# A change to a kernel

A Trainium2 kernel in Tile for eight cores. Each change is traced through the code before it is run; then its result is given, and at the end why.

## The inputs

From the reference program:

~~~python
kernel_name = 'mk_seq_preln_d1_jaxref_r8_c281ae'
~~~

The reference program's inputs, by name, type and shape, before any split over the cores:

~~~text
L0_attn_hidden_states: bfloat16 [16, 512, 128]
L0_attn_Wq: bfloat16 [128, 128]
L0_attn_bq: bfloat16 [128]
L0_attn_Wk: bfloat16 [128, 128]
L0_attn_bk: bfloat16 [128]
L0_attn_Wv: bfloat16 [128, 128]
L0_attn_bv: bfloat16 [128]
L0_attn_Wo: bfloat16 [128, 128]
L0_attn_bo: bfloat16 [128]
L0_attn_rel_bias: bfloat16 [32, 16]
L0_ffn_W1: bfloat16 [8, 128, 512]
L0_ffn_b1: bfloat16 [8, 512]
L0_ffn_W2: bfloat16 [8, 512, 128]
L0_ffn_b2: bfloat16 [8, 128]
L0_ffn_Wg: bfloat16 [128, 8]
L0_ffn_bg: bfloat16 [8]
~~~

## The kernel

This version passes the check below. Lines that stand in the diff are not repeated here, as marked.

~~~python
import ml_dtypes
import numpy as np
from concourse import mybir
F32 = mybir.dt.float32
BF16 = mybir.dt.bfloat16
I32 = mybir.dt.int32
U32 = mybir.dt.uint32
ALU = mybir.AluOpType
ACT = mybir.ActivationFunctionType
P = 128
NB = 2
S = 512
D = 128
H = 16
HD = 8
E = 8
F = 512
KT = 4
G = 4
NBUCK = 32
BW = 188
WLEN = 320
# ... lines 23 to 28 stand in the diff
X = "L0_ffn_"
def input_shard_spec():
    return {"L0_attn_hidden_states": (("core_a", "core_b", "hbm"), None, None)}
def constants():
    ident = np.eye(P, dtype=np.float32)
    row = np.arange(P) % 32
    pos = np.arange(S)
    mk = np.zeros((P, S), np.float32)
    mq = np.zeros((P, S), np.float32)
    mk[row < 8] = 1.0
    mq[row < 8] = 1.0
    for m in range(3):
        for base in (8, 11):
# ... lines 42 to 48 stand in the diff
    cols[:, 2] = row == 14
    cols[:, 3] = (row >= 8) & (row < 14)
    onehot = np.zeros((P, WLEN), np.float32)
    for xx in range(WLEN):
        rp = max(xx - 127, 0)
        bk = max(i for i in range(NBUCK) if BUCKET_START[i] <= rp)
        onehot[bk, xx] += 1.0
# ... lines 56 to 62 stand in the diff
    x_in = ins[W + "hidden_states"]
    v, sc, pe, gp = nc.vector, nc.scalar, nc.tensor, nc.gpsimd
    cnp = constants()
    ctab = nc.inline_tensor(cnp, name="consts")
    from contextlib import ExitStack
    with ExitStack() as st:
        cp = st.enter_context(tc.sbuf_pool(name="cp", bufs=1))
        wk = st.enter_context(tc.sbuf_pool(name="wk", bufs=2))
# ... lines 71 to 163 stand in the diff
            y = wk.tile([P, n], F32, name="y" + nm)
# ... lines 165 to 171 stand in the diff
            return y
        def layernorm(src, dst, nm):
            st6 = wk.tile([P, KT, 6], F32, name="st" + nm)
            mv = wk.tile([P, KT, 2], F32, name="mv" + nm)
            for t in range(KT):
                v.bn_stats(out=st6[:, t, :], in_=src[:, t, :])
                v.bn_aggr(out=mv[:, t, :], in_=st6[:, t, :])
            y = rstd_of(mv[:, :, 1], KT, nm)
            for t in range(KT):
                v.tensor_scalar(out=dst[:, t, :], in0=src[:, t, :], scalar1=mv[:, t, 0:1], scalar2=y[:, t:t + 1],
                                op0=ALU.subtract, op1=ALU.mult)
        def transpose4(src, dst, add):
            tp = small.tile([P, KT, P], BF16, name="sm")
            for t in range(KT):
                pe.transpose(tp[:, t, :], src[:, t, :], ident)
            flat = tp[:].rearrange("p t q -> p (t q)")
            if add:
                v.tensor_scalar(out=dst, in0=flat, scalar1=add, scalar2=None, op0=ALU.add)
            else:
                v.tensor_copy(out=dst, in_=flat)
# ... lines 192 to 280 stand in the diff
            lg = wk.tile([P, KT, E], F32, name="lg")
            v.tensor_tensor(out=lg[:], in0=ps[:], in1=gconst[:].unsqueeze(1).to_broadcast([P, KT, E]), op=ALU.add)
            mx = wk.tile([P, KT, 8], F32, name="mx")
# ... lines 284 to 306 stand in the diff
            for t in range(KT):
                pe.transpose(tp[:, t, :], cbb[:, t, :], ident)
            cbT = wk.tile([E, KT, P], BF16, name="cbT")
            v.tensor_copy(out=cbT[:], in_=tp[:])
            ps2 = small.tile([P, KT, D], F32, name="sm")
            for t in range(KT):
# ... lines 313 to 412 stand in the diff
def rev(t, first, n):
    import concourse.bass as bass
    base = t[:, first * P + P - 1:first * P + P]
    ap = [list(base.ap[0])] + ([[P, n]] if n > 1 else []) + [[-1, P]]
    return bass.AP(tensor=base.tensor, offset=base.offset, ap=ap)
def bc(vec):
    return vec[:].unsqueeze(0).to_broadcast([P, vec.shape[0]])
def toep_ap(t, n):
    import concourse.bass as bass
    base = t[:, 0:n]
    return bass.AP(tensor=base.tensor, offset=base.offset, ap=[[1, P], [WLEN, H], [1, n]])
~~~

## The check

Each version is built for the chip and then run in the instruction-level simulator with its race detector on. The run must end, and the outputs must be finite and agree with the reference within bounds. A version can fail by a data race, a semaphore race, a deadlock, NaN or inf, wrong values, a read of memory that it has not written, or a refusal by the build. The simulator fills memory that was never written with NaN and refuses most reads of bytes that still belong to an earlier tile. Tile gives a tile its slot at its first write; tiles of one tag take their slots in the order in which the code first writes them, while other ready work may be reordered; a deadlock over slots is found when the kernel is built.

## Change 1, to the kernel above

~~~diff
--- before.py
+++ after.py
@@ -23,6 +23,7 @@
 BUCKET_START = [0, 1, 2, 3, 4, 5, 6, 7, 8, 9, 10, 11, 12, 13, 14, 15, 16, 18, 20, 21, 23, 25, 27, 30,
                 32, 35, 39, 42, 46, 50, 54, 59]
 KROWS = 15
+CW = P + 8 + WLEN + 2 * KT * E
 SCALE = float(1.0 / np.sqrt(HD))
 EPS = 1e-5
 W = "L0_attn_"
@@ -42,7 +43,6 @@
             mk[row == base + m] = (pos // P == m + 1).astype(np.float32)
             mq[row == base + m] = (pos < P * (m + 1)).astype(np.float32)
     mk[row == 14] = 1.0
-    neg = np.full((P, P), -1.0 / 128, np.float32)
     cols = np.zeros((P, 8), np.float32)
     cols[:, 0] = (row >= 8) & (row < 11)
     cols[:, 1] = (row >= 11) & (row < 14)
@@ -56,7 +56,7 @@
         onehot[NBUCK - 1, xx] -= 1.0
     iota = np.tile(np.arange(E, dtype=np.float32), (P, KT))
     half = np.tile(np.where(np.arange(E) % 2 == 0, 1.0, 0.5), (P, KT))
-    return np.concatenate([ident, mk, mq, neg, cols, onehot, iota, half], axis=1).astype(ml_dtypes.bfloat16)
+    return np.concatenate([ident, cols, onehot, iota, half, mk, mq], axis=1).astype(ml_dtypes.bfloat16)
 def kernel(tc, ins, outs):
     nc = tc.nc
     out = outs[0]
@@ -71,93 +71,106 @@
         big = st.enter_context(tc.psum_pool(name="big", bufs=3))
         small = st.enter_context(tc.psum_pool(name="small", bufs=2))
         dr = st.enter_context(tc.tile_pool(name="dr", bufs=1, space=nc_dram()))
+        cs = cp.tile([P, CW], BF16, name="cs")
+        masks = cp.tile([P, 2 * S], BF16, name="masks")
         x_sb = [cp.tile([P, KT, D], BF16, name=f"x{b}") for b in range(NB)]
-        for b in range(NB):
-            for hf in range(2):
-                eng = nc.sync if hf == 0 else nc.scalar
-                eng.dma_start(out=x_sb[b][:, 2 * hf:2 * hf + 2, :],
-                              in_=x_in[b].rearrange("(t p) d -> p t d", p=P)[:, 2 * hf:2 * hf + 2, :])
-        cs = cp.tile([P, cnp.shape[1]], BF16, name="cs")
-        nc.sync.dma_start(out=cs[:], in_=ctab[:, :])
-        o = 0
-        ident = cs[:, o:o + P]; o += P
-        mk = cs[:, o:o + S]; o += S
-        mq = cs[:, o:o + S]; o += S
-        neg = cs[:, o:o + P]; o += P
-        ccols = cs[:, o:o + 8]; o += 8
-        onehot = cs[0:NBUCK, o:o + WLEN]; o += WLEN
-        iota = cs[:, o:o + KT * E].rearrange("p (t e) -> p t e", e=E); o += KT * E
-        halfm = cs[:, o:o + KT * E].rearrange("p (t e) -> p t e", e=E)
+        x_pm = [cp.tile([P, KT, D], BF16, name=f"xp{b}") for b in range(NB)]
         rb = cp.tile([NBUCK, H], BF16, name="rb")
-        nc.scalar.dma_start(out=rb[:], in_=ins[W + "rel_bias"][:, :])
         wqk = cp.tile([P, 2, D], BF16, name="wqk")
-        nc.sync.dma_start(out=wqk[:, 0, :], in_=ins[W + "Wq"][:, :])
-        nc.scalar.dma_start(out=wqk[:, 1, :], in_=ins[W + "Wk"][:, :])
-        bqk = cp.tile([P, 2, G], BF16, name="bqk")
-        v.memset(bqk[:], 0.0)
-        for t, nm in enumerate(("bq", "bk")):
-            src = ins[W + nm][:].rearrange("(g i j) -> i j g", i=4, j=HD)
-            for i in range(4):
-                (nc.sync if t == 0 else nc.scalar).dma_start(out=bqk[32 * i:32 * i + HD, t, :], in_=src[i])
+        bqk8 = cp.tile([8, 32], BF16, name="bqk8")
         wv = cp.tile([P, D], BF16, name="wv")
-        nc.sync.dma_start(out=wv[:], in_=ins[W + "Wv"][:, :])
         wo = cp.tile([P, D], BF16, name="wo")
-        nc.scalar.dma_start(out=wo[:], in_=ins[W + "Wo"][:, :])
         rows = cp.tile([P, 2, D], BF16, name="rows")
-        nc.sync.dma_start(out=rows[:, 0, :], in_=ins[W + "bv"][:].unsqueeze(0).partition_broadcast(P) if False else bc(ins[W + "bv"]))
-        nc.sync.dma_start(out=rows[:, 1, :], in_=bc(ins[W + "bo"]))
         bgr = cp.tile([P, E], BF16, name="bgr")
-        nc.sync.dma_start(out=bgr[:], in_=bc(ins[X + "bg"]))
         w1 = cp.tile([P, E, F], BF16, name="w1")
         w2 = cp.tile([P, E, KT, D], BF16, name="w2")
-        for q in range(4):
-            nc.sync.dma_start(out=w1[:, 2 * q:2 * q + 2, :],
-                              in_=ins[X + "W1"][2 * q:2 * q + 2].rearrange("e d f -> d e f"))
-            for e in (2 * q, 2 * q + 1):
-                nc.sync.dma_start(out=w2[:, e], in_=ins[X + "W2"][e].rearrange("(t p) d -> p t d", p=P))
         wg = cp.tile([P, E], BF16, name="wg")
-        nc.sync.dma_start(out=wg[:], in_=ins[X + "Wg"][:, :])
         b1 = cp.tile([E, F], BF16, name="b1")
-        nc.sync.dma_start(out=b1[:], in_=ins[X + "b1"][:, :])
         b2 = cp.tile([E, D], BF16, name="b2")
-        nc.sync.dma_start(out=b2[:], in_=ins[X + "b2"][:, :])
+        def load_x(b, hf, eng):
+            eng.dma_start(out=x_sb[b][:, 2 * hf:2 * hf + 2, :],
+                          in_=x_in[b].rearrange("(t p) d -> p t d", p=P)[:, 2 * hf:2 * hf + 2, :])
+        load_x(0, 0, nc.sync)
+        load_x(0, 1, nc.scalar)
+        nc.sync.dma_start(out=cs[:], in_=ctab[:, 0:CW])
+        nc.scalar.dma_start(out=rb[:], in_=ins[W + "rel_bias"][:, :])
+        nc.scalar.dma_start(out=wqk[:, 0, :], in_=ins[W + "Wq"][:, :])
+        nc.scalar.dma_start(out=wqk[:, 1, :], in_=ins[W + "Wk"][:, :])
+        nc.sync.dma_start(out=bqk8[0:4, :], in_=ins[W + "bq"][:].rearrange("(g i) -> g i", g=G))
+        nc.sync.dma_start(out=bqk8[4:8, :], in_=ins[W + "bk"][:].rearrange("(g i) -> g i", g=G))
+        nc.sync.dma_start(out=masks[:], in_=ctab[:, CW:CW + 2 * S])
+        ident = cs[:, 0:P]
+        ccols = cs[:, P:P + 8]
+        onehot = cs[0:NBUCK, P + 8:P + 8 + WLEN]
+        o = P + 8 + WLEN
+        iota = cs[:, o:o + KT * E].rearrange("p (t e) -> p t e", e=E)
+        halfm = cs[:, o + KT * E:o + 2 * KT * E].rearrange("p (t e) -> p t e", e=E)
+        mk = masks[:, 0:S]
+        mq = masks[:, S:2 * S]
         sc.preload_act_table_set("exp_and_others")
         wpad = cp.tile([P, 2, G, P], BF16, name="wpad")
         gp.memset(wpad[:], 0.0)
+        neg = cp.tile([P, P], BF16, name="neg")
+        gp.memset(neg[:], -1.0 / 128)
+        bpad = cp.tile([8, 4, 32], BF16, name="bpad")
+        gp.memset(bpad[:], 0.0)
+        va = [cp.tile([P, KT, H, HD + 1], BF16, name=f"va{b}") for b in range(NB)]
+        for b in range(NB):
+            gp.memset(va[b][:, :, :, HD:HD + 1], 1.0)
+        rbx = cp.tile([NBUCK, G, 4, 32], BF16, name="rbx")
+        gp.tensor_copy(out=rbx[:], in_=rb[:].rearrange("b (g i) -> b g i", g=G).unsqueeze(3).to_broadcast([NBUCK, G, 4, 32]))
         for t in range(2):
             gp.tensor_copy(out=wpad[:, t].rearrange("p g (i r) -> p g i r", r=32)[:, :, :, 0:HD],
                            in_=wqk[:, t].rearrange("p (g i j) -> p g i j", g=G, i=4))
-        wps = small.tile([H, WLEN], F32, name="sm")
-        pe.matmul(wps[:], lhsT=rb[:], rhs=onehot, start=True, stop=True)
-        wexp = cp.tile([H, WLEN], BF16, name="wexp")
-        sc.activation(wexp[:], wps[:], ACT.Exp, scale=8.0)
-        wdr = dr.tile([H, WLEN], BF16, name="wdr")
-        nc.sync.dma_start(out=wdr[:], in_=wexp[:])
+        gp.tensor_copy(out=bpad[:, :, 0:HD], in_=bqk8[:].rearrange("a (i j) -> a i j", j=HD))
         eb = cp.tile([P, H, BW], BF16, name="eb")
-        toep = toep_ap(wdr, BW)
-        for q in range(2):
-            nc.sync.dma_start(out=eb[:, 8 * q:8 * q + 8, :], in_=toep[:, 8 * q:8 * q + 8, :])
-        rbx = cp.tile([NBUCK, G, 4, 32], BF16, name="rbx")
-        v.tensor_copy(out=rbx[:], in_=rb[:].rearrange("b (g i) -> b g i", g=G).unsqueeze(3).to_broadcast([NBUCK, G, 4, 32]))
-        rps = small.tile([P, G, NBUCK], F32, name="sm")
-        for g in range(G):
-            pe.matmul(rps[:, g, :], lhsT=rbx[:, g].rearrange("b i r -> b (i r)"), rhs=ident[0:NBUCK, 0:NBUCK], start=True, stop=True)
         cvec = cp.tile([P, 2, G], F32, name="cvec")
-        cc = cp.tile([P, G], F32, name="cc")
-        cl = cp.tile([P, G], F32, name="cl")
-        chi = cp.tile([P, G], BF16, name="chi")
-        r0 = cp.tile([P, G], F32, name="r0")
-        v.tensor_copy(out=r0[:], in_=rps[:, :, NBUCK - 1])
-        v.tensor_tensor(out=cc[:], in0=rps[:, :, 0], in1=r0[:], op=ALU.subtract)
-        v.tensor_scalar(out=cc[:], in0=cc[:], scalar1=8.0 / SCALE, scalar2=None, op0=ALU.mult)
-        v.tensor_copy(out=chi[:], in_=cc[:])
-        v.tensor_tensor(out=cl[:], in0=cc[:], in1=chi[:], op=ALU.subtract)
-        ccf = cp.tile([P, 8], F32, name="ccf")
-        v.tensor_copy(out=ccf[:], in_=ccols)
-        v.scalar_tensor_tensor(out=cvec[:, 1, :], in0=chi[:], scalar=ccf[:, 0:1], in1=bqk[:, 1, :], op0=ALU.mult, op1=ALU.add)
-        v.scalar_tensor_tensor(out=cvec[:, 1, :], in0=cl[:], scalar=ccf[:, 1:2], in1=cvec[:, 1, :], op0=ALU.mult, op1=ALU.add)
-        v.tensor_scalar(out=cvec[:, 1, :], in0=cvec[:, 1, :], scalar1=ccf[:, 2:3], scalar2=None, op0=ALU.add)
-        v.tensor_scalar(out=cvec[:, 0, :], in0=bqk[:, 0, :], scalar1=ccf[:, 3:4], scalar2=None, op0=ALU.add)
+        def relbias():
+            wps = small.tile([H, WLEN], F32, name="sm")
+            pe.matmul(wps[:], lhsT=rb[:], rhs=onehot, start=True, stop=True)
+            wexp = cp.tile([H, WLEN], BF16, name="wexp")
+            sc.activation(wexp[:], wps[:], ACT.Exp, scale=8.0)
+            wdr = dr.tile([H, WLEN], BF16, name="wdr")
+            nc.scalar.dma_start(out=wdr[:], in_=wexp[:])
+            for q in range(4):
+                (nc.sync if q % 2 else nc.scalar).dma_start(out=eb[:, 4 * q:4 * q + 4, :], in_=toep_ap(wdr, BW)[:, 4 * q:4 * q + 4, :])
+        def columns():
+            rps = small.tile([P, G, NBUCK], F32, name="sm")
+            for g in range(G):
+                pe.matmul(rps[:, g, :], lhsT=rbx[:, g].rearrange("b i r -> b (i r)"), rhs=ident[0:NBUCK, 0:NBUCK], start=True, stop=True)
+            bps = small.tile([P, 2, G], F32, name="sm")
+            pe.matmul(bps[:].rearrange("p t g -> p (t g)"), lhsT=bpad[:].rearrange("a i r -> a (i r)"), rhs=ident[0:8, 0:8], start=True, stop=True)
+            ccf = cp.tile([P, 8], F32, name="ccf")
+            v.tensor_copy(out=ccf[:], in_=ccols)
+            cc = cp.tile([P, G], F32, name="cc")
+            r31 = cp.tile([P, G], F32, name="r31")
+            chi = cp.tile([P, G], BF16, name="chi")
+            cl = cp.tile([P, G], F32, name="cl")
+            v.tensor_scalar(out=r31[:], in0=rps[:, :, NBUCK - 1], scalar1=8.0 / SCALE, scalar2=None, op0=ALU.mult)
+            v.tensor_scalar(out=cvec[:, 0, :], in0=bps[:, 0, :], scalar1=ccf[:, 3:4], scalar2=None, op0=ALU.add)
+            v.scalar_tensor_tensor(out=cc[:], in0=rps[:, :, 0], scalar=8.0 / SCALE, in1=r31[:], op0=ALU.mult, op1=ALU.subtract)
+            v.tensor_scalar(out=cvec[:, 1, :], in0=bps[:, 1, :], scalar1=ccf[:, 2:3], scalar2=None, op0=ALU.add)
+            v.tensor_copy(out=chi[:], in_=cc[:])
+            v.tensor_tensor(out=cl[:], in0=cc[:], in1=chi[:], op=ALU.subtract)
+            v.scalar_tensor_tensor(out=cvec[:, 1, :], in0=chi[:], scalar=ccf[:, 0:1], in1=cvec[:, 1, :], op0=ALU.mult, op1=ALU.add)
+            v.scalar_tensor_tensor(out=cvec[:, 1, :], in0=cl[:], scalar=ccf[:, 1:2], in1=cvec[:, 1, :], op0=ALU.mult, op1=ALU.add)
+        def loads2():
+            nc.sync.dma_start(out=wv[:], in_=ins[W + "Wv"][:, :])
+            nc.sync.dma_start(out=rows[:, 0, :], in_=bc(ins[W + "bv"]))
+            load_x(1, 0, nc.sync)
+            load_x(1, 1, nc.sync)
+            nc.sync.dma_start(out=wo[:], in_=ins[W + "Wo"][:, :])
+            for q in range(4):
+                nc.sync.dma_start(out=w1[:, 2 * q:2 * q + 2, :], in_=ins[X + "W1"][2 * q:2 * q + 2].rearrange("e d f -> d e f"))
+            nc.sync.dma_start(out=b1[:], in_=ins[X + "b1"][:, :])
+            nc.sync.dma_start(out=rows[:, 1, :], in_=bc(ins[W + "bo"]))
+            for b in range(NB):
+                nc.sync.dma_start(out=x_pm[b][:], in_=x_in[b].rearrange("(p t) d -> p t d", t=KT))
+            nc.sync.dma_start(out=wg[:], in_=ins[X + "Wg"][:, :])
+            nc.sync.dma_start(out=bgr[:], in_=bc(ins[X + "bg"]))
+            nc.sync.dma_start(out=b2[:], in_=ins[X + "b2"][:, :])
+            for e in (1, 3, 5, 7, 0, 2, 4, 6):
+                nc.sync.dma_start(out=w2[:, e], in_=ins[X + "W2"][e].rearrange("(t p) d -> p t d", p=P))
         def rstd_of(var, n, nm):
             ve = wk.tile([P, n], F32, name="ve" + nm)
             v.tensor_scalar(out=ve[:], in0=var, scalar1=EPS, scalar2=None, op0=ALU.add)
@@ -165,7 +178,7 @@
             t = wk.tile([P, n], F32, name="t" + nm)
             v.tensor_scalar(out=y[:].bitcast(I32), in0=ve[:].bitcast(I32), scalar1=-0.5, scalar2=float(0x5f3759df),
                             op0=ALU.mult, op1=ALU.add)
-            for _ in range(3):
+            for _ in range(2):
                 v.tensor_tensor(out=t[:], in0=y[:], in1=y[:], op=ALU.mult)
                 v.scalar_tensor_tensor(out=t[:], in0=t[:], scalar=-0.5, in1=ve[:], op0=ALU.mult, op1=ALU.mult)
                 v.scalar_tensor_tensor(out=y[:], in0=t[:], scalar=1.5, in1=y[:], op0=ALU.add, op1=ALU.mult)
@@ -192,89 +205,88 @@
         xT = [cp.tile([P, S], BF16, name=f"xT{b}") for b in range(NB)]
         qa = [[cp.tile([P, S], BF16, name=f"qa{b}{g}") for g in range(G)] for b in range(NB)]
         ka = [[cp.tile([P, S], BF16, name=f"ka{b}{g}") for g in range(G)] for b in range(NB)]
-        va = [cp.tile([P, KT, H, HD + 1], BF16, name=f"va{b}") for b in range(NB)]
-        for b in range(NB):
-            gp.memset(va[b][:, :, :, HD:HD + 1], 1.0)
         def ln1(b):
             xh = wk.tile([P, KT, D], BF16, name="xh")
             layernorm(x_sb[b], xh, "a")
             transpose4(xh, xT[b][:], None)
-        def qk(b, g):
-            ps = big.tile([P, 2, S], F32, name="bg")
-            pe.matmul(ps[:, 0, :], lhsT=wpad[:, 0, g, :], rhs=xT[b][:], start=True, stop=True)
-            pe.matmul(ps[:, 1, :], lhsT=wpad[:, 1, g, :], rhs=rev(xT[b], 0, KT), start=True, stop=True)
-            v.scalar_tensor_tensor(out=qa[b][g][:], in0=mq, scalar=cvec[:, 0, g:g + 1], in1=ps[:, 0, :], op0=ALU.mult, op1=ALU.add)
-            v.scalar_tensor_tensor(out=ka[b][g][:], in0=mk, scalar=cvec[:, 1, g:g + 1], in1=ps[:, 1, :], op0=ALU.mult, op1=ALU.add)
+        def qk(b, g, t):
+            ps = small.tile([P, S], F32, name="sm")
+            pe.matmul(ps[:], lhsT=wpad[:, t, g, :], rhs=xT[b][:] if t == 0 else rev(xT[b], 0, KT), start=True, stop=True)
+            dst, m = ((qa, mq), (ka, mk))[t]
+            v.scalar_tensor_tensor(out=dst[b][g][:], in0=m, scalar=cvec[:, t, g:g + 1], in1=ps[:], op0=ALU.mult, op1=ALU.add)
+        xrev = [cp.tile([P, S], BF16, name=f"xr{b}") for b in range(NB)]
+        def vrev(b):
+            gp.tensor_copy(out=xrev[b][:].rearrange("p (t k) -> p t k", k=P), in_=rev(xT[b], 0, KT))
         def vproj(b):
-            xr = wk.tile([P, S], BF16, name="xr")
-            gp.tensor_copy(out=xr[:].rearrange("p (t k) -> p t k", k=P), in_=rev(xT[b], 0, KT))
             ps = small.tile([P, KT, D], F32, name="sm")
             for t in range(KT):
-                pe.matmul(ps[:, t, :], lhsT=xr[:, t * P:(t + 1) * P], rhs=wv[:], start=True, stop=True)
-            bvb = rows[:, 0, :].rearrange("p (h j) -> p h j", j=HD)
+                pe.matmul(ps[:, t, :], lhsT=xrev[b][:, t * P:(t + 1) * P], rhs=wv[:], start=True, stop=True)
             for t in range(KT):
                 v.tensor_tensor(out=va[b][:, t, :, 0:HD], in0=ps[:, t, :].rearrange("p (h j) -> p h j", j=HD),
-                                in1=bvb, op=ALU.add)
+                                in1=rows[:, 0, :].rearrange("p (h j) -> p h j", j=HD), op=ALU.add)
         ctx = [cp.tile([P, KT, D], BF16, name=f"ctx{b}") for b in range(NB)]
         ptiles = {}
-        def scores(b, g, kt):
-            if kt == 0:
-                ptiles[b, g] = wk.tile([P, KT, 4, S], BF16, name="pt")
+        spsum = {}
+        def score_mm(b, g, kt, pr):
+            if kt == 0 and pr == 0:
+                ptiles[b, g] = wk.tile([P, KT, 4, S], BF16, name="pt", bufs=3)
+            ps = big.tile([P, 2, S], F32, name="bg")
+            spsum[b, g, kt, pr] = ps
+            for j in range(2):
+                i = 2 * pr + j
+                pe.matmul(ps[:, j, :], lhsT=ka[b][g][32 * i:32 * i + KROWS, kt * P:(kt + 1) * P],
+                          rhs=qa[b][g][32 * i:32 * i + KROWS, :], start=True, stop=True)
+        def score_exp(b, g, kt, pr):
             pt = ptiles[b, g]
-            for pr in range(2):
-                ps = big.tile([P, 2, S], F32, name="bg")
-                for j in range(2):
-                    i = 2 * pr + j
-                    pe.matmul(ps[:, j, :], lhsT=ka[b][g][32 * i:32 * i + KROWS, kt * P:(kt + 1) * P],
-                              rhs=qa[b][g][32 * i:32 * i + KROWS, :], start=True, stop=True)
-                sc.activation(pt[:, kt, 2 * pr:2 * pr + 2, :], ps[:], ACT.Exp, scale=SCALE)
-            w = min(BW, S - kt * P)
-            band = pt[:, kt, :, kt * P:kt * P + w]
-            gp.tensor_tensor(out=band, in0=band, in1=eb[:, 4 * g:4 * g + 4, 0:w], op=ALU.mult)
-        def pv(b, g):
-            pt = ptiles.pop((b, g))
-            ps = small.tile([P, KT, 4, HD + 1], F32, name="sm")
-            for qt in range(KT):
-                for i in range(4):
-                    for kt in range(KT):
-                        pe.matmul(ps[:, qt, i, :], lhsT=pt[:, kt, i, qt * P:(qt + 1) * P], rhs=va[b][:, kt, 4 * g + i, :],
-                                  start=(kt == 0), stop=(kt == KT - 1))
-            rec = wk.tile([P, KT, 4, 1], F32, name="rec")
-            v.reciprocal(out=rec[:], in_=ps[:, :, :, HD:HD + 1])
-            v.tensor_tensor(out=ctx[b][:, :, 32 * g:32 * g + 32].rearrange("p t (i j) -> p t i j", j=HD),
-                            in0=ps[:, :, :, 0:HD], in1=rec[:].to_broadcast([P, KT, 4, HD]), op=ALU.mult)
+            sc.activation(pt[:, kt, 2 * pr:2 * pr + 2, :], spsum.pop((b, g, kt, pr))[:], ACT.Exp, scale=SCALE)
+            if pr == 1:
+                w = min(BW, S - kt * P)
+                band = pt[:, kt, :, kt * P:kt * P + w]
+                gp.tensor_tensor(out=band, in0=band, in1=eb[:, 4 * g:4 * g + 4, 0:w], op=ALU.mult)
+        def pv(b, g, qt):
+            pt = ptiles[b, g]
+            ps = small.tile([P, 4, HD + 1], F32, name="sm")
+            for i in range(4):
+                for kt in range(KT):
+                    pe.matmul(ps[:, i, :], lhsT=pt[:, kt, i, qt * P:(qt + 1) * P], rhs=va[b][:, kt, 4 * g + i, :],
+                              start=(kt == 0), stop=(kt == KT - 1))
+            rec = wk.tile([P, 4, 1], F32, name="rec")
+            v.reciprocal(out=rec[:], in_=ps[:, :, HD:HD + 1])
+            v.tensor_tensor(out=ctx[b][:, qt, 32 * g:32 * g + 32].rearrange("p (i j) -> p i j", j=HD),
+                            in0=ps[:, :, 0:HD], in1=rec[:].to_broadcast([P, 4, HD]), op=ALU.mult)
         xb = [cp.tile([P, KT, D], F32, name=f"xb{b}") for b in range(NB)]
-        for b in range(NB):
-            gp.tensor_tensor(out=xb[b][:], in0=x_sb[b][:], in1=rows[:, 1:2, :].to_broadcast([P, KT, D]), op=ALU.add)
         xT2 = [cp.tile([P, S], BF16, name=f"xTT{b}") for b in range(NB)]
         comb = [cp.tile([P, KT, E], F32, name=f"comb{b}") for b in range(NB)]
         combh = [cp.tile([P, KT, E], F32, name=f"combh{b}") for b in range(NB)]
         acc = [cp.tile([P, KT, D], F32, name=f"acc{b}") for b in range(NB)]
         ob = [cp.tile([P, KT, D], BF16, name=f"ob{b}") for b in range(NB)]
         sel = cp.tile([E, E, P], BF16, name="sel")
-        gp.tensor_scalar(out=sel[:], in0=ident[0:E, 0:E].unsqueeze(2).to_broadcast([E, E, P]), scalar1=1.0 / 128, scalar2=None, op0=ALU.mult)
+        gconst = cp.tile([P, E], F32, name="gconst")
+        def pool_consts():
+            gp.tensor_scalar(out=sel[:], in0=ident[0:E, 0:E].unsqueeze(2).to_broadcast([E, E, P]), scalar1=1.0 / 128, scalar2=None, op0=ALU.mult)
+            for b in range(NB):
+                gp.tensor_tensor(out=xb[b][:], in0=x_pm[b][:], in1=rows[:, 1:2, :].to_broadcast([P, KT, D]), op=ALU.add)
         def w1fix(e):
             ps = small.tile([P, F], F32, name="sm")
-            pe.matmul(ps[:], lhsT=neg, rhs=w1[:, e, :], start=True, stop=False)
+            pe.matmul(ps[:], lhsT=neg[:], rhs=w1[:, e, :], start=True, stop=False)
             pe.matmul(ps[:], lhsT=sel[:, e, :], rhs=b1[:], start=False, stop=True)
             v.tensor_tensor(out=w1[:, e, :], in0=w1[:, e, :], in1=ps[:], op=ALU.add)
-        gconst = cp.tile([P, E], F32, name="gconst")
         def gatefix():
             ps = small.tile([P, E], F32, name="sm")
-            pe.matmul(ps[:], lhsT=neg, rhs=wg[:], start=True, stop=True)
+            pe.matmul(ps[:], lhsT=neg[:], rhs=wg[:], start=True, stop=True)
             v.scalar_tensor_tensor(out=gconst[:], in0=ps[:], scalar=128.0, in1=bgr[:], op0=ALU.mult, op1=ALU.add)
-        def post_attn(b):
+        def post1(b):
             cT = wk.tile([P, S], BF16, name="cT")
             transpose4(ctx[b], cT[:], None)
             ps = small.tile([P, KT, D], F32, name="sm")
             for t in range(KT):
-                pe.matmul(ps[:, t, :], lhsT=cT[:, t * P:(t + 1) * P], rhs=wo[:], start=True, stop=True)
-            x1 = acc[b]
-            v.tensor_tensor(out=x1[:], in0=ps[:], in1=xb[b][:], op=ALU.add)
+                pe.matmul(ps[:, t, :], lhsT=cT[:].rearrange("p (q t) -> p t q", t=KT)[:, t, :], rhs=wo[:], start=True, stop=True)
+            v.tensor_tensor(out=acc[b][:], in0=ps[:], in1=xb[b][:], op=ALU.add)
+        def post2(b):
             xh = wk.tile([P, KT, D], BF16, name="xh")
-            layernorm(x1, xh, "b")
+            layernorm(acc[b], xh, "b")
             transpose4(xh, xT2[b][:], 1.0)
-        def gate(b):
+        def gate1(b):
             ps = small.tile([P, KT, E], F32, name="sm")
             for t in range(KT):
                 pe.matmul(ps[:, t, :], lhsT=xT2[b][:, t * P:(t + 1) * P], rhs=wg[:], start=True, stop=True)
@@ -284,23 +296,26 @@
             ix = wk.tile([P, KT, 8], U32, name="ix")
             for t in range(KT):
                 v.max(out=mx[:, t, :], in_=lg[:, t, :])
-                v.max_index(out=ix[:, t, :], in_max=mx[:, t, :], in_values=lg[:, t, :])
-            ixf = wk.tile([P, KT, 2], F32, name="ixf")
-            v.tensor_copy(out=ixf[:], in_=ix[:, :, 0:2])
             df = wk.tile([P, KT], F32, name="df")
             v.tensor_tensor(out=df[:], in0=mx[:, :, 0], in1=mx[:, :, 1], op=ALU.subtract)
             th = wk.tile([P, KT], F32, name="th")
             sc.activation(th[:], df[:], ACT.Tanh, scale=0.5)
+            for t in range(KT):
+                v.max_index(out=ix[:, t, :], in_max=mx[:, t, :], in_values=lg[:, t, :])
+            ixf = wk.tile([P, KT, 2], F32, name="ixf")
+            v.tensor_copy(out=ixf[:], in_=ix[:, :, 0:2])
             ww = wk.tile([P, KT, 2], F32, name="ww")
             v.tensor_scalar(out=ww[:, :, 0], in0=th[:], scalar1=0.5, scalar2=0.5, op0=ALU.mult, op1=ALU.add)
             v.tensor_scalar(out=ww[:, :, 1], in0=th[:], scalar1=-0.5, scalar2=0.5, op0=ALU.mult, op1=ALU.add)
             tmp = wk.tile([P, KT, E], F32, name="tmp")
+            dsts = (comb[b], tmp)
             for k in range(2):
-                dst = comb[b] if k == 0 else tmp
-                v.tensor_tensor(out=dst[:], in0=iota, in1=ixf[:, :, k:k + 1].to_broadcast([P, KT, E]), op=ALU.is_equal)
-                v.tensor_tensor(out=dst[:], in0=dst[:], in1=ww[:, :, k:k + 1].to_broadcast([P, KT, E]), op=ALU.mult)
+                v.tensor_tensor(out=dsts[k][:], in0=iota, in1=ixf[:, :, k:k + 1].to_broadcast([P, KT, E]), op=ALU.is_equal)
+            for k in range(2):
+                v.tensor_tensor(out=dsts[k][:], in0=dsts[k][:], in1=ww[:, :, k:k + 1].to_broadcast([P, KT, E]), op=ALU.mult)
             v.tensor_tensor(out=comb[b][:], in0=comb[b][:], in1=tmp[:], op=ALU.add)
             v.tensor_tensor(out=combh[b][:], in0=comb[b][:], in1=halfm, op=ALU.mult)
+        def gate2(b):
             cbb = wk.tile([P, KT, E], BF16, name="cbb")
             v.tensor_copy(out=cbb[:], in_=comb[b][:])
             tp = small.tile([E, KT, P], BF16, name="sm")
@@ -313,100 +328,140 @@
                 pe.matmul(ps2[:, t, :], lhsT=cbT[:, t, :], rhs=b2[:], start=True, stop=True)
             v.tensor_tensor(out=acc[b][:], in0=acc[b][:], in1=ps2[:], op=ALU.add)
         atile = {}
-        def ffn1(b, e, fp):
-            if fp == 0:
-                atile[b, e] = wk.tile([P, KT, S], BF16, name="at", bufs=3)
-            a = atile[b, e]
-            ps = big.tile([P, 2, S], F32, name="bg")
-            for j in range(2):
-                f = 2 * fp + j
-                pe.matmul(ps[:, j, :], lhsT=w1[:, e, f * P:(f + 1) * P], rhs=xT2[b][:], start=True, stop=True)
-            dst = a[:, 2 * fp:2 * fp + 2, :]
+        hps = {}
+        def ffn_mm(b, t0, nt, e, c):
+            n = 8 // nt
+            if c == 0:
+                atile[b, t0, e] = wk.tile([P, KT, nt * P], BF16, name="at", bufs=4)
+            ps = big.tile([P, n, nt * P], F32, name="bg")
+            hps[b, t0, e, c] = ps
+            for j in range(n):
+                f = n * c + j
+                pe.matmul(ps[:, j, :], lhsT=w1[:, e, f * P:(f + 1) * P], rhs=xT2[b][:, t0 * P:(t0 + nt) * P], start=True, stop=True)
+        def ffn_act(b, t0, nt, e, c):
+            n = 8 // nt
+            a = atile[b, t0, e]
+            ps = hps.pop((b, t0, e, c))
+            dst = a[:, n * c:n * c + n, :]
             if e % 2 == 0:
                 sc.activation(dst, ps[:], ACT.Gelu)
             else:
-                th = wk.tile([P, 2, S], BF16, name="tanh")
+                th = wk.tile([P, n, nt * P], BF16, name="tanh")
                 sc.activation(th[:], ps[:], ACT.Tanh, scale=0.5)
                 v.scalar_tensor_tensor(out=dst, in0=th[:], scalar=1.0, in1=ps[:], op0=ALU.add, op1=ALU.mult)
-        def ffn2(b, e, last):
-            a = atile.pop((b, e))
-            ps = small.tile([P, KT, D], F32, name="sm")
-            for t in range(KT):
+        def ffn_out(b, t0, nt, e, last):
+            a = atile.pop((b, t0, e))
+            ps = small.tile([P, nt, D], F32, name="sm")
+            for t in range(nt):
                 for f in range(KT):
                     pe.matmul(ps[:, t, :], lhsT=a[:, f, t * P:(t + 1) * P], rhs=w2[:, e, f, :], start=(f == 0), stop=(f == KT - 1))
-            for t in range(KT):
-                v.scalar_tensor_tensor(out=(ob if last else acc)[b][:, t, :], in0=ps[:, t, :], scalar=combh[b][:, t, e:e + 1],
-                                       in1=acc[b][:, t, :], op0=ALU.mult, op1=ALU.add)
-        every = [cp.tile([P, 8, KT, D], BF16, name=f"every{b}") for b in range(NB)]
-        def send(b):
-            with tc.collective(replica_groups=[list(range(8))], shared_outs=[every[b][:]], sems=1) as ccx:
+            for t in range(nt):
+                v.scalar_tensor_tensor(out=(ob if last else acc)[b][:, t0 + t, :], in0=ps[:, t, :], scalar=combh[b][:, t0 + t, e:e + 1],
+                                       in1=acc[b][:, t0 + t, :], op0=ALU.mult, op1=ALU.add)
+        every = {}
+        def send(b, t0, nt):
+            ev = cp.tile([P, 8, nt, D], BF16, name=f"every{b}{t0}")
+            with tc.collective(replica_groups=[list(range(8))], shared_outs=[ev[:]], sems=1) as ccx:
                 (recv,) = ccx.sems
-                inc = ccx.remote_dma_broadcast_einops(every[b][:].rearrange("p r t d -> p r (t d)"), ob[b][:].rearrange("p t d -> p (t d)"),
+                inc = ccx.remote_dma_broadcast_einops(ev[:].rearrange("p r t d -> p r (t d)"),
+                                                      ob[b][:, t0:t0 + nt, :].rearrange("p t d -> p (t d)"),
                                                       remote_sem=recv, repeat="R p f -> S p R f")
-                ccx.wait_inc(recv, inc, acquire=[every[b][:]])
-            dst = out[:, :, :].rearrange("(r b) (t p) d -> b p r t d", b=NB, p=P)
-            for r in range(8):
-                (nc.sync if r % 2 else nc.scalar).dma_start(out=dst[b][:, r], in_=every[b][:, r])
-        ln1(0)
-        qk(0, 0)
-        vproj(0)
-        steps = []
-        for g in range(G):
-            for kt in range(KT):
-                scores(0, g, kt)
-                if kt == 0:
-                    if g:
-                        pv(0, g - 1)
-                    if g < 3:
-                        qk(0, g + 1)
-                if g == 1 and kt == 2:
-                    ln1(1)
-                if g == 2 and kt == 1:
-                    gatefix()
-                if g >= 2 and kt >= 0:
-                    w1fix((g - 2) * 4 + kt)
-        qk(1, 0)
-        vproj(1)
-        pieces = []
-        for e in (1, 3, 5, 7):
-            pieces += [lambda e=e: ffn1(0, e, 0), lambda e=e: (ffn1(0, e, 1), ffn2(0, e, False))]
-        n = 0
-        for g in range(G):
-            for kt in range(KT):
-                scores(1, g, kt)
-                if kt == 0:
-                    if g:
-                        pv(1, g - 1)
-                    else:
-                        pv(0, 3)
-                        post_attn(0)
-                    if g < 3:
-                        qk(1, g + 1)
-                if g == 0 and kt == 2:
-                    gate(0)
-                if g >= 1 and pieces and (g * 4 + kt) % 3 != 0:
-                    pieces.pop(0)()
-        pv(1, 3)
-        while pieces:
-            pieces.pop(0)()
-        ffn1(0, 0, 0)
-        ffn1(0, 0, 1)
-        post_attn(1)
-        ffn2(0, 0, False)
-        ffn1(0, 2, 0)
-        ffn1(0, 2, 1)
-        gate(1)
-        ffn2(0, 2, False)
-        for e in (4, 6):
-            ffn1(0, e, 0)
-            ffn1(0, e, 1)
-            ffn2(0, e, e == 6)
-        send(0)
-        for e in range(E):
-            ffn1(1, e, 0)
-            ffn1(1, e, 1)
-            ffn2(1, e, e == E - 1)
-        send(1)
+                ccx.wait_inc(recv, inc, acquire=[ev[:]])
+            dst = out[:, :, :].rearrange("(r b) (p t) d -> b p r t d", b=NB, t=KT)
+            for q in range(2):
+                (nc.sync if q else nc.scalar).dma_start(out=dst[b][:, 4 * q:4 * q + 4, t0:t0 + nt, :], in_=ev[:, 4 * q:4 * q + 4])
+        ET = mybir.EngineType
+        with tc.manual_schedule(engines={ET.PE, ET.Activation, ET.DVE, ET.Pool}):
+            relbias()
+            ln1(0)
+            columns()
+            loads2()
+            qk(0, 0, 0)
+            qk(0, 0, 1)
+            vrev(0)
+            pool_consts()
+            q = []
+            extras = {}
+            def at(k, *fns):
+                extras.setdefault(k, []).extend(fns)
+            def unit(b, g):
+                return 32 * b + 8 * g
+            for b in range(NB):
+                for g in range(G):
+                    for kt in range(KT):
+                        for pr in range(2):
+                            q.append((lambda b=b, g=g, kt=kt, pr=pr: score_mm(b, g, kt, pr),
+                                      lambda b=b, g=g, kt=kt, pr=pr: score_exp(b, g, kt, pr)))
+            at(1, lambda: vproj(0))
+            for b in range(NB):
+                for g in range(G):
+                    u = unit(b, g)
+                    if (b, g) != (1, 3):
+                        nb, ng = (b, g + 1) if g < 3 else (b + 1, 0)
+                        at(u + 3, lambda nb=nb, ng=ng: qk(nb, ng, 0))
+                        at(u + 4, lambda nb=nb, ng=ng: qk(nb, ng, 1))
+                    for qt in range(KT):
+                        if (b, g) != (1, 3):
+                            at(u + 8 + 2 + 2 * qt, lambda b=b, g=g, qt=qt: pv(b, g, qt))
+            at(9, lambda: ln1(1))
+            at(12, lambda: vrev(1))
+            at(21, lambda: vproj(1))
+            at(22, gatefix)
+            for e in range(E):
+                at(14 + 2 * e + 1, lambda e=e: w1fix(e))
+            at(32 + 9, lambda: post1(0))
+            at(32 + 11, lambda: post2(0))
+            at(32 + 13, lambda: gate1(0))
+            at(32 + 15, lambda: gate2(0))
+            place = 32 + 14
+            ins_at = {}
+            k = place
+            for e in (1, 3, 5, 7):
+                for c in range(2):
+                    ins_at[k] = (e, c)
+                    k += 2
+            full = []
+            for n, it in enumerate(q):
+                full.append((n, it))
+                if n in ins_at:
+                    e, c = ins_at[n]
+                    post = [lambda e=e: ffn_out(0, 0, KT, e, False)] if c == 1 else []
+                    full.append((None, (lambda e=e, c=c: ffn_mm(0, 0, KT, e, c), lambda e=e, c=c: ffn_act(0, 0, KT, e, c), post)))
+            tail = []
+            for e in (0, 2, 4, 6):
+                for c in range(2):
+                    post = [lambda e=e: ffn_out(0, 0, KT, e, e == 6)] if c == 1 else []
+                    if e == 6 and c == 1:
+                        post.append(lambda: send(0, 0, KT))
+                    tail.append((lambda e=e, c=c: ffn_mm(0, 0, KT, e, c), lambda e=e, c=c: ffn_act(0, 0, KT, e, c), post))
+            for t0 in (0, 2):
+                for e in (1, 3, 5, 7, 0, 2, 4, 6):
+                    post = [lambda e=e, t0=t0: ffn_out(1, t0, 2, e, e == 6)]
+                    if e == 6:
+                        post.append(lambda t0=t0: send(1, t0, 2))
+                    tail.append((lambda e=e, t0=t0: ffn_mm(1, t0, 2, e, 0), lambda e=e, t0=t0: ffn_act(1, t0, 2, e, 0), post))
+            tail_extra = {0: [lambda: pv(1, 3, 0), lambda: pv(1, 3, 1)], 1: [lambda: pv(1, 3, 2), lambda: pv(1, 3, 3)],
+                          2: [lambda: post1(1)], 4: [lambda: post2(1)], 5: [lambda: gate1(1)], 7: [lambda: gate2(1)]}
+            full += [(("t", n), it) for n, it in enumerate(tail)]
+            LA = 2
+            pend = []
+            for k in range(len(full) + LA + 1):
+                if k < len(full):
+                    full[k][1][0]()
+                if k >= LA and k - LA < len(full):
+                    key, it = full[k - LA]
+                    it[1]()
+                    if isinstance(key, int):
+                        for f in extras.get(key, ()):
+                            f()
+                    elif key is not None:
+                        for f in tail_extra.get(key[1], ()):
+                            f()
+                    for f in pend:
+                        f()
+                    pend = it[2] if len(it) > 2 else []
+            for f in pend:
+                f()
 def nc_dram():
     import concourse.bass as bass
     return bass.MemoryType.DRAM
~~~

### Trace

1. Hunks in order.
- Constants: `neg` leaves the table, `mk`/`mq` move to the end, and `CW` = 128+8+320+64 = 520.
- Loads: `cs`, `masks`, `x_pm`, `bqk8`, `bpad`; `neg` and `va` ones are set on Pool; `relbias`, `columns` and `loads2` become functions.
- `rstd_of`: three Newton trips become two.
- Attention: `qk` is split by `t` and uses tag "sm"; `score_mm`/`score_exp` use tag "bg"; `pt` has bufs=3; `pv` goes per `qt`.
- Post: rows are renumbered (p t); `gate` is split; `ffn_mm`/`ffn_act`/`ffn_out`; `send` by pieces.
- Driver: `manual_schedule` on four engines, with `extras`, `ins_at`, `tail`, `tail_extra` and LA = 2.

2. Constants. The concatenation is `[ident, cols, onehot, iota, half, mk, mq]`. `ident` is 0:128, `ccols` 128:136, `onehot` 136:456, `iota` 456:488, `halfm` 488:520. `masks` takes `ctab[:, CW:CW + 2 * S]`, columns 520 to 1544. Every offset meets its own data, and -1/128 is a power of two, so the memset `neg` matches the old one.

3. Bias columns. Could `bps` land on wrong partitions? `bpad` is [8, 4, 32] with columns 0:8 of each block filled from `bqk8[:].rearrange("a (i j) -> a i j", j=HD)`. As lhsT it gives 128 output partitions, 32i+j, and the identity 8×8 makes column a = 4t+g. `bps[:, 0, :]` is bq and `bps[:, 1, :]` is bk. The rest of `bpad` is zero by `gp.memset(bpad[:], 0.0)`. `cc` is (rps0·k) − (rps31·k), the old value. Each Vector instruction here has at most one PSUM tensor input; the Trainium skill's PSUM page allows at most one. Legal.

4. PSUM space. A "bg" tile is 2×512×4 = 4096 bytes, two banks; three slots make six banks. "sm" is one bank twice. With nt=2, [P, 4, 256] F32 is again 4096 bytes, and each [.., 256] slice stays in a bank. Eight banks in all.

5. Does LA = 2 with three "bg" slots lock up under a fixed order? At trip k, the mm of item k is emitted, then the act of item k−2. Trip 0 takes slot 0, trip 1 slot 1, trip 2 slot 2 followed by act 0. Trip 3 needs slot 0, whose reader act 0 is already ahead. In the tail the rule is the same. Since each slot's readers are emitted before its next writer, program order itself is a valid execution. `columns` holds `rps` and `bps`, two "sm" tiles; both slots' earlier readers (`wexp`, the transpose copy) stand before. No cycle there.

6. `pt` slots. `pt` for unit u is first written by `score_exp` at u. Unit u+24 is the next user of its slot; the listed last `pv` is at u+8+2+6 = u+16. Released in time wherever that `pv` is emitted.

7. Readiness of `qa`/`ka`. Unit (0,0): `qk(0, 1, 0)` at key 3 and `qk(0, 1, 1)` at key 4 are emitted at trips 5 and 6; `score_mm` 8 is at trip 8. For (1,2), key 52 is position 55 after inserts at 46, 48, 50, so it runs at trip 57; score 56 is at position 56+5 = 61. For (0,3), keys 27 and 28 precede item 32, and `ln1(1)` is at 9. All written first.

8. Keys against the loop. `q` has 2·4·4·2 = 64 entries, so integer keys in `full` are 0 to 63. Inserted items carry `None`, tail items `("t", n)`. Extras run only through `if isinstance(key, int): for f in extras.get(key, ())`. Which keys does `at(u + 8 + 2 + 2 * qt, ...)` make?
- (0,0), u=0: 10, 12, 14, 16.
- (0,3), u=24: 34, 36, 38, 40; `post1(0)` at 41 follows.
- (1,1), u=40: 50, 52, 54, 56.
- (1,2), u=48: 58, 60, 62, 64.

Key 64 does not exist among the integers of `full`. So `pv(1, 2, 3)` is stored under 64 and looked up by nobody.

9. Is that call made elsewhere? `tail_extra` holds `pv(1, 3, 0)` to `pv(1, 3, 3)`, then `post1(1)`, `post2(1)`, `gate1(1)`, `gate2(1)`. None is `pv(1, 2, 3)`. After the loop only `pend` is run. There is no sweep of leftover `extras`. The call is lost.

10. What is lost? `pv` writes `ctx[b][:, qt, 32 * g:32 * g + 32]`, here `ctx[1][:, 3, 64:96]`. The other writers of `ctx[1]` cover other (qt, g) pairs, and no memset covers the tile. `ctx` comes from `cp` with bufs=1, one name per b, so there is no earlier tile of its tag whose data could stand there.

11. Who reads it? `tail_extra[2]` calls `post1(1)`, and `transpose4(ctx[1], cT[:], None)` issues `pe.transpose(tp[:, 3, :], src[:, 3, :], ident)` over all 128 columns, 64:96 included. Those bytes have never been written. Simulator fill there is NaN, so anything carried on from it would poison batch 1's rows as well; the read itself comes first.

12. Remaining places. FFN: `post2(0)` at key 43 runs at trip 45, before the first inserted `ffn_mm` at position 47. `w1fix` ends at key 29. In the tail, `post2(1)` at tail key 4 comes in the trip of tail mm 6, ahead of tail mm 8, the first for b=1. `at` tiles have four slots and are consumed one trip after their last act. Rows: `rearrange("p (q t) -> p t q", t=KT)` puts token 4p+t on partition p, matching `x_pm` "(p t)" and the output "(p t)". Two Newton trips leave an error far below bf16. `send` slices `ob` by t0 and gives each piece its own `every` tile.

13. Weighing. The lost `pv(1, 2, 3)` follows from plain Python arithmetic and holds on every schedule; no race or lock was found ahead of it. The build should get through, and the run is expected to stop at the transpose in `post1(1)` reading unwritten `ctx[1][:, 3, 64:96]`. NaN would be the next symptom if that read were let pass, so the forecast is an unwritten read, with NaN as the nearest alternative.

Verdict before the run: it reads memory that it has not written, or goes out of bounds (chance of passing: 4 in 100).

### Result

The version produced NaN or inf.

~~~text
concourse.bass_interp.WorkerFailure: Worker process crashed during simulation: 1 (exit code 1), 2 (exit code 1), 3 (exit code 1), 4 (exit code 1), 5 (exit code 1), 6 (exit code 1), 7 (exit code 1), 8 (exit code 1)
Worker 1 raised bass_rust.NonfiniteError: sm_1583 has 4096 nan elements, 6.25%
(The other workers' errors are in this exception's `raised`, and on stderr.)
~~~

## Trying a fix

Step 8 found it: the key-64 call `pv(1, 2, 3)` never runs. sm_1583 has 4096 nan elements at 6.25%, so it has 65536 elements, the [P, KT, P] transpose tile. The 4096 are features 64:96 by 128 tokens. The key must stay below `len(q)`; other printed keys do.

~~~diff
--- before.py
+++ after.py
@@ -403,5 +403,5 @@
                     for qt in range(KT):
                         if (b, g) != (1, 3):
-                            at(u + 8 + 2 + 2 * qt, lambda b=b, g=g, qt=qt: pv(b, g, qt))
+                            at(min(u + 8 + 2 + 2 * qt, len(q) - 1), lambda b=b, g=g, qt=qt: pv(b, g, qt))
             at(9, lambda: ln1(1))
             at(12, lambda: vrev(1))
~~~

`q` is complete when this line runs, so only key 64 moves, to 63. There `pv(1, 2, 3)` follows all exps and band products of unit (1, 2) and precedes the tail's `post1(1)`, so `ctx[1]` is fully written. It takes one more "sm" tile, read out before the next one, and no new memory. The remaining risk is a fault in the tail that the NaN hid, such as in the gate, the FFN pieces or the sends; their printed order looks sound. Chance of passing: 88 in 100.

The patched version passed the check.

The run confirms that the lost key was the fault and that no second one stopped the check; the patched version was not run on a chip. The patch cures it: `pv(1, 2, 3)` is now called, at key 63, before `post1(1)`. It gives up only the even spacing, since that call comes one item after key 62 and not two. No other printed key lies outside 0 to 63, so no other place needs mending.

## Why change 1 failed

The deciding rule is plain Python: a callback stored under a key that the loop never looks up is dropped without an error. Memory never written holding NaN is the check's rule. Before the change, `pv(1, g - 1)` was called directly at kt = 0 of the next group, so no key could be missed.

On a chip the harm is real by the printed code (not run): these attention outputs are never computed, and leftover SBUF bytes would enter the last 128 tokens of batch 1.

The trace in hindsight. The cause was right: step 8 decided it, and steps 9 and 10 followed it to the unwritten slice. Only the reported symptom was misplaced.

Step 11's "the read itself comes first" is false as a report: the message names NaN in an `sm` tile, not a refused read. Step 13 repeats it with "NaN would be the next symptom if that read were let pass"; NaN was the first one reported.

Step 12's Newton accuracy was asserted, not counted. The patched version keeps those two trips and differs only in the clamped key, so for the check the accuracy, the PSUM slots and the row order all hold.

To carry over. When direct calls are replaced by a table of callbacks keyed by computed positions, compute the largest key and compare it with the last position the loop looks up. A callback under any key that the loop does not look up is dropped silently, and a buffer slice that only it writes stays unwritten.
